# A change to a kernel

A Trainium2 kernel in Tile. Each change is traced through the code before it is run; then its result is given, and at the end why.

## The inputs

From the reference program:

~~~python
kernel_name = 'mk_adj_resnorm_d2_adj_512_70ba11'
def setup_inputs(seed: int = 0):
    np.random.seed(seed)
    _w = jnp.asarray
    def _rec_inputs():
        import jax
        import jax.numpy as jnp
        _gk = jax.random.key(seed)
        x = -0.0005207 + 1.001 * jax.random.normal(jax.random.fold_in(_gk, 1), (64, 256, 512), jnp.float32)
        _a = jax.random.bernoulli(jax.random.fold_in(_gk, 2), 0.0625, (64, 256, 256))
        _a = jnp.logical_or(_a, jnp.eye(256, dtype=bool))
        _af = _a.astype(jnp.float32)
        adj = _af
        _nm = jnp.ones((64, 256), dtype=bool)
        nodemask = _nm
        return x, adj, nodemask
    x, adj, nodemask = _rec_inputs()
    def _L0_gnn_setup():
        import jax, jax.numpy as jnp
        import numpy as np
        N = 4096
        F_IN = 512
        UNITS = 64
        HEADS = 8
        NEG_BIG = -10000000000.0
        key = jax.random.key(seed)
        ks = jax.random.split(key, 7)
        X = jax.random.normal(ks[0], (1, N, F_IN), dtype=jnp.float32)
        A = (jax.random.uniform(ks[1], (1, N, N)) < 0.008).astype(jnp.float32)
        A = jnp.maximum(A, jnp.eye(N, dtype=jnp.float32)[None])
        glorot = lambda k, shp: jax.random.uniform(k, shp, jnp.float32, -1.0, 1.0) * jnp.sqrt(6.0 / (shp[-2] + shp[-1]))
        W = glorot(ks[2], (HEADS, F_IN, UNITS))
        b = jnp.zeros((HEADS, UNITS), dtype=jnp.float32)
        a_self = glorot(ks[3], (HEADS, UNITS, 1))[..., 0]
        a_neigh = glorot(ks[4], (HEADS, UNITS, 1))[..., 0]
        return {'X': X, 'A': A, 'W': W, 'b': b, 'a_self': a_self, 'a_neigh': a_neigh}
    _L0_gnn_all = _L0_gnn_setup()
    _L0_gnn_in = {k: v for k, v in _L0_gnn_all.items() if k in ('W', 'b', 'a_self', 'a_neigh', )}
    del _L0_gnn_all
    def _L1_gnn_setup():
        import jax, jax.numpy as jnp
        import numpy as np
        HEADS = 8
        DIM_HEAD = 64
        LA = 0.33
        LD = 0.33
        LG = 0.33
        key = jax.random.key(seed)
        ks = jax.random.split(key, 6)
        B, N, D = (4, 1024, 512)
        inner = HEADS * DIM_HEAD
        x = jax.random.normal(ks[0], (B, N, D), jnp.float32)
        mask = jax.random.uniform(ks[1], (B, N)) < 0.9
        adjacency_mat = (jax.random.uniform(ks[2], (B, N, N)) < 0.05).astype(jnp.float32)
        distance_mat = jax.random.uniform(ks[3], (B, N, N), jnp.float32) * 5.0
        W_qkv = jax.random.normal(ks[4], (D, inner * 3), jnp.float32) * 0.02
        W_out = jax.random.normal(ks[5], (inner, D), jnp.float32) * 0.02
        b_out = jnp.zeros((D,), jnp.float32)
        return {'x': x, 'mask': mask, 'adjacency_mat': adjacency_mat, 'distance_mat': distance_mat, 'W_qkv': W_qkv, 'W_out': W_out, 'b_out': b_out}
    _L1_gnn_all = _L1_gnn_setup()
    _L1_gnn_in = {k: v for k, v in _L1_gnn_all.items() if k in ('W_qkv', 'W_out', 'b_out', )}
    del _L1_gnn_all
    return {
        "x": x,
        "adj": adj,
        "nodemask": nodemask,
        "L0_gnn_W": _L0_gnn_in["W"],
        "L0_gnn_b": _L0_gnn_in["b"],
        "L0_gnn_a_self": _L0_gnn_in["a_self"],
        "L0_gnn_a_neigh": _L0_gnn_in["a_neigh"],
        "L1_gnn_W_qkv": _L1_gnn_in["W_qkv"],
        "L1_gnn_W_out": _L1_gnn_in["W_out"],
        "L1_gnn_b_out": _L1_gnn_in["b_out"],
    }
~~~

## The kernel

This version passes the check below.

~~~python
from contextlib import ExitStack
import concourse.bass as bass
import concourse.tile as tile
from concourse import mybir
from concourse.masks import make_identity
from concourse._compat import with_exitstack
FT = mybir.dt.float32
U8 = mybir.dt.uint8
AF = mybir.ActivationFunctionType
ALU = mybir.AluOpType
AX = mybir.AxisListType
@with_exitstack
def kernel_body(
    ctx: ExitStack,
    tc: tile.TileContext,
    x: bass.AP,
    adj: bass.AP,
    nodemask: bass.AP,
    w0: bass.AP,
    b0: bass.AP,
    a_self: bass.AP,
    a_neigh: bass.AP,
    w_qkv: bass.AP,
    w_out: bass.AP,
    b_out: bass.AP,
    out: bass.AP,
):
    nc = tc.nc
    P = 128
    NB, N, F = x.shape
    H, _, U = w0.shape
    T = N // P
    C = F // P
    HG = H // 2
    UA = U + 1
    NEG = 1e10
    HIDE = 2.0**100
    TINY = 1e-30
    LA = 0.33
    L_BOTH = 0.33
    EPS = 1e-5
    consts = ctx.enter_context(tc.tile_pool(name="consts", bufs=1))
    io = ctx.enter_context(tc.tile_pool(name="io", bufs=3))
    work = ctx.enter_context(tc.tile_pool(name="work", bufs=2))
    small = ctx.enter_context(tc.tile_pool(name="small", bufs=4))
    dram = ctx.enter_context(
        tc.tile_pool(name="dram", bufs=3, space=bass.MemoryType.DRAM)
    )
    psum = ctx.enter_context(
        tc.tile_pool(name="psum", bufs=2, space=bass.MemoryType.PSUM)
    )
    def ps_tile(shape, tag, name):
        return psum.tile(shape, FT, tag=tag, name=name)
    X, ADJ, MROW = {}, {}, {}
    def load(b):
        X[b] = io.tile([P, T, F], FT, tag="x", name=f"x_{b}", bufs=3)
        nc.sync.dma_start(X[b], x[b].rearrange("(t p) f -> p t f", p=P))
        ADJ[b] = io.tile([P, T, N], FT, tag="adj", name=f"adj_{b}", bufs=3)
        nc.sync.dma_start(ADJ[b], adj[b].rearrange("(t p) n -> p t n", p=P))
        MROW[b] = io.tile([P, N], U8, tag="mask", name=f"mask_{b}", bufs=4)
        nc.sync.dma_start(MROW[b], nodemask[b].partition_broadcast(P))
    load(0)
    w0_sb = consts.tile([P, C, H, U], FT, name="w0_sb")
    for c in range(C):
        nc.sync.dma_start(
            w0_sb[:, c], w0[:, c * P : (c + 1) * P, :].rearrange("h p u -> p h u")
        )
    mask_sb = consts.tile([NB, N], U8, name="mask_sb")
    nc.sync.dma_start(mask_sb, nodemask)
    b0_bc = consts.tile([P, F], FT, name="b0_bc")
    nc.scalar.dma_start(b0_bc, b0.rearrange("h u -> (h u)").partition_broadcast(P))
    bo_bc = consts.tile([P, F], FT, name="bo_bc")
    nc.scalar.dma_start(bo_bc, b_out.partition_broadcast(P))
    wqkv_sb = consts.tile([P, C, 3, H, U], FT, name="wqkv_sb")
    for c in range(C):
        for s in range(3):
            nc.scalar.dma_start(
                wqkv_sb[:, c, s],
                w_qkv[c * P : (c + 1) * P, :].rearrange(
                    "p (h s u) -> p s h u", s=3, u=U
                )[:, s],
            )
    wo_sb = consts.tile([P, C, F], FT, name="wo_sb")
    nc.scalar.dma_start(wo_sb, w_out.rearrange("(c p) f -> p c f", p=P))
    ident = consts.tile([P, P], FT, name="ident")
    make_identity(nc, ident)
    eps = consts.tile([P, 1], FT, name="eps")
    nc.vector.memset(eps, EPS)
    neg = consts.tile([P, 1], FT, name="neg")
    nc.vector.memset(neg, -NEG)
    mhalf = consts.tile([P, T], FT, name="mhalf")
    nc.vector.memset(mhalf, -0.5)
    wa = consts.tile([P, C, 2, H], FT, name="wa")
    for s, a in enumerate((a_self, a_neigh)):
        a_bc = work.tile([P, H, U], FT, tag="oT", name=f"a_bc_{s}", bufs=1)
        nc.sync.dma_start(
            a_bc.rearrange("p h u -> p (h u)"),
            a.rearrange("h u -> (h u)").partition_broadcast(P),
        )
        for c in range(C):
            prod = work.tile([P, H, U], FT, tag="o", name=f"prod_{c}_{s}")
            nc.vector.tensor_mul(prod, w0_sb[:, c], a_bc)
            nc.vector.tensor_reduce(wa[:, c, s], prod, AX.X, ALU.add)
    for c in range(C):
        nc.vector.tensor_scalar_mul(wqkv_sb[:, c, 0], wqkv_sb[:, c, 0], U**-0.5)
    maskf = consts.tile([NB, N], FT, name="maskf")
    nc.vector.tensor_copy(maskf, mask_sb)
    pm = ps_tile([P, T, NB], "tr", "pm")
    for t in range(T):
        nc.tensor.transpose(
            pm[:, t, :], maskf[:, t * P : (t + 1) * P], ident[:NB, :NB]
        )
    hide = consts.tile([P, T, NB], FT, name="hide")
    nc.vector.tensor_scalar(hide, pm, -1.0, HIDE, op0=ALU.add, op1=ALU.mult)
    m33 = consts.tile([P, T, NB], FT, name="m33")
    nc.vector.tensor_scalar_mul(m33, pm, L_BOTH)
    mla = consts.tile([P, T, NB], FT, name="mla")
    nc.vector.tensor_scalar_mul(mla, pm, LA)
    def transposed(src, dst, b, what):
        def one(t):
            pt = ps_tile([P, C, P], "tr", f"pt_{what}_{b}_{t}")
            for c in range(C):
                nc.tensor.transpose(
                    pt[:, c, :], src[:, t, c * P : (c + 1) * P], ident
                )
            nc.scalar.copy(dst[:, :, t * P : (t + 1) * P], pt)
        return one
    def weighted(g, t, weights, v, b, what):
        av = ps_tile([P, HG, UA], "av", f"av_{what}_{b}_{g}_{t}")
        for k in range(HG):
            h = g * HG + k
            for j in range(T):
                nc.tensor.matmul(
                    av[:, k, :],
                    weights[h][:, j, t * P : (t + 1) * P],
                    v[:, j, h, :],
                    start=(j == 0),
                    stop=(j == T - 1),
                )
        return av
    def layernorm(dst, src, b, what):
        mv = small.tile([P, T, 2], FT, tag="mv", name=f"mv_{what}_{b}")
        for t in range(T):
            st = small.tile([P, 6], FT, tag="st", name=f"st_{what}_{b}_{t}")
            nc.vector.bn_stats(st, src[:, t, :])
            nc.vector.bn_aggr(mv[:, t, :], st)
        rstd = small.tile([P, T], FT, tag="rstd", name=f"rstd_{what}_{b}")
        nc.gpsimd.tensor_scalar_add(rstd, mv[:, :, 1], EPS)
        nc.gpsimd.tensor_tensor(rstd, rstd, mhalf, op=ALU.pow)
        for t in range(T):
            nc.vector.tensor_scalar(
                dst[:, t, :],
                src[:, t, :],
                mv[:, t, 0:1],
                rstd[:, t : t + 1],
                ALU.subtract,
                ALU.mult,
            )
    V0, GB, CCOL, AT, CT = {}, {}, {}, {}, {}
    def proj0(b):
        xT = work.tile([P, C, N], FT, tag="xT", name=f"xT_{b}")
        feat = work.tile([P, T, H, U], FT, tag="feat", name=f"feat_{b}", bufs=1)
        V0[b] = work.tile([P, T, H, UA], FT, tag="v0", name=f"v0_{b}")
        GB[b] = work.tile([P, H, N + 1], FT, tag="gb", name=f"gb_{b}")
        AT[b] = work.tile([P, T, N], FT, tag="at", name=f"at_{b}")
        CT[b] = work.tile([P, T, N], FT, tag="ct", name=f"ct_{b}", bufs=3)
        ecol = small.tile([P, T, 2, H], FT, tag="ecol", name=f"ecol_{b}", bufs=2)
        CCOL[b] = small.tile([P, T, H], FT, tag="ccol", name=f"ccol_{b}", bufs=2)
        wcol = small.tile([P, T, H], FT, tag="wcol", name=f"wcol_{b}", bufs=2)
        tr = transposed(X[b], xT, b, "x")
        def adjacency():
            pa = ps_tile([P, T, N], "tr", f"pa_{b}")
            for j in range(T):
                for t in range(T):
                    nc.tensor.transpose(
                        pa[:, j, t * P : (t + 1) * P],
                        ADJ[b][:, t, j * P : (j + 1) * P],
                        ident,
                    )
            far = work.tile([P, T, N], FT, tag="far", name=f"far_{b}", bufs=1)
            nc.scalar.activation(far, pa, AF.Exp, scale=-1.0)
            nc.scalar.activation(AT[b], pa, AF.Exp, bias=neg, scale=NEG)
            nc.vector.tensor_add(CT[b], pa, far)
            mrow = small.tile([P, N], FT, tag="mrow", name=f"mrow_{b}", bufs=2)
            nc.gpsimd.tensor_copy(mrow, MROW[b])
            for j in range(T):
                nc.vector.scalar_tensor_tensor(
                    CT[b][:, j, :],
                    CT[b][:, j, :],
                    m33[:, j, b : b + 1],
                    mrow,
                    op0=ALU.mult,
                    op1=ALU.mult,
                )
            nc.gpsimd.tensor_scalar(
                mrow, mrow, -LA / N, LA / N, op0=ALU.mult, op1=ALU.add
            )
            for j in range(T):
                nc.gpsimd.tensor_add(CT[b][:, j, :], CT[b][:, j, :], mrow)
        def logits():
            pe = ps_tile([P, T, 2 * H], "mm", f"pe_{b}")
            for t in range(T):
                for c in range(C):
                    nc.tensor.matmul(
                        pe[:, t, :],
                        xT[:, c, t * P : (t + 1) * P],
                        wa[:, c].rearrange("p s h -> p (s h)"),
                        start=(c == 0),
                        stop=(c == C - 1),
                    )
            nc.vector.tensor_copy(ecol.rearrange("p t s h -> p t (s h)"), pe)
        def rows():
            pr = ps_tile([H, 2, N], "tr", f"pr_{b}")
            for s in range(2):
                for t in range(T):
                    nc.tensor.transpose(
                        pr[:, s, t * P : (t + 1) * P], ecol[:, t, s, :], ident
                    )
            grow = small.tile([H, N + 1], FT, tag="grow", name=f"grow_{b}", bufs=2)
            nb = small.tile([H, 1], FT, tag="nb", name=f"nb_{b}", bufs=2)
            nc.vector.tensor_reduce(grow[:, N : N + 1], pr[:, 1, :], AX.X, ALU.max)
            nc.vector.tensor_scalar_mul(nb, grow[:, N : N + 1], -0.8)
            nc.scalar.activation(
                grow[:, :N], pr[:, 0, :], AF.Exp, bias=nb, scale=-0.8
            )
            nc.vector.tensor_scalar(
                grow[:, :N], grow[:, :N], 1.0, TINY, op0=ALU.min, op1=ALU.max
            )
            gs = dram.tile([H, N + 1], FT, tag="gs", name=f"gs_{b}")
            nc.sync.dma_start(gs, grow)
            nc.sync.dma_start(
                GB[b].rearrange("p h n -> p (h n)"),
                gs.rearrange("h n -> (h n)").partition_broadcast(P),
            )
            nd = small.tile([P, T, H], FT, tag="nd", name=f"nd_{b}", bufs=2)
            nc.vector.tensor_sub(
                nd,
                ecol[:, :, 1, :],
                GB[b][:, :, N].unsqueeze(1).to_broadcast([P, T, H]),
            )
            nc.scalar.activation(CCOL[b], nd, AF.Exp, scale=0.8)
            nc.scalar.activation(wcol, nd, AF.Exp, scale=0.2)
        def features(t):
            pf = ps_tile([P, F], "mm", f"pf_{b}_{t}")
            for c in range(C):
                nc.tensor.matmul(
                    pf,
                    xT[:, c, t * P : (t + 1) * P],
                    w0_sb[:, c].rearrange("p h u -> p (h u)"),
                    start=(c == 0),
                    stop=(c == C - 1),
                )
            nc.scalar.copy(feat[:, t].rearrange("p h u -> p (h u)"), pf)
            nc.gpsimd.tensor_mul(
                V0[b][:, t, :, :U],
                feat[:, t],
                wcol[:, t, :].unsqueeze(2).to_broadcast([P, H, U]),
            )
            nc.gpsimd.tensor_copy(V0[b][:, t, :, U], wcol[:, t, :])
        return [
            *(lambda t=t: tr(t) for t in range(T)),
            logits,
            adjacency,
            rows,
            *(lambda t=t: features(t) for t in range(T)),
        ]
    X1 = {}
    def attend0(b):
        o = work.tile([P, T, F], FT, tag="o", name=f"o0_{b}")
        X1[b] = io.tile([P, T, F], FT, tag="x1", name=f"x1_{b}", bufs=3)
        pT = {}
        def weights(h):
            pT[h] = work.tile([P, T, N], FT, tag="pT", name=f"pT_{b}_{h}", bufs=6)
            for j in range(T):
                nc.vector.scalar_tensor_tensor(
                    pT[h][:, j, :],
                    GB[b][:, h, :N],
                    CCOL[b][:, j, h : h + 1],
                    AT[b][:, j, :],
                    op0=ALU.max,
                    op1=ALU.mult,
                )
        def values(g, t):
            av = weighted(g, t, pT, V0[b], b, "h0")
            rec = small.tile([P, HG], FT, tag="rec", name=f"rec0_{b}_{g}_{t}")
            nc.vector.reciprocal(rec, av[:, :, U])
            s = slice(g * HG * U, (g + 1) * HG * U)
            nc.vector.tensor_mul(
                o[:, t, s].rearrange("p (h u) -> p h u", u=U),
                av[:, :, :U],
                rec.unsqueeze(2).to_broadcast([P, HG, U]),
            )
            nc.gpsimd.tensor_add(o[:, t, s], o[:, t, s], b0_bc[:, s])
        def end():
            for t in range(T):
                nc.vector.scalar_tensor_tensor(
                    o[:, t, :], o[:, t, :], 0.0, X[b][:, t, :], op0=ALU.max, op1=ALU.add
                )
            layernorm(X1[b], o, b, "l0")
            X.pop(b)
        steps = []
        for g in range(2):
            steps += [lambda h=h: weights(h) for h in range(g * HG, (g + 1) * HG)]
            steps += [lambda g=g, t=t: values(g, t) for t in range(T)]
        return steps + [end]
    QK, V1 = {}, {}
    def proj1(b):
        hT = work.tile([P, C, N], FT, tag="xT", name=f"hT_{b}")
        QK[b] = work.tile([P, HG, 2, N], FT, tag="qk", name=f"qk_{b}")
        V1[b] = work.tile([P, T, H, UA], FT, tag="v1", name=f"v1_{b}")
        tr = transposed(X1[b], hT, b, "h")
        def qk(g):
            pq = ps_tile([P, 2, N], "mm", f"pq_{b}_{g}")
            for s in range(2):
                for c in range(C):
                    nc.tensor.matmul(
                        pq[:, s, :],
                        wqkv_sb[:, c, s, 2 * g : 2 * g + 2, :].rearrange(
                            "p h u -> p (h u)"
                        ),
                        hT[:, c, :],
                        start=(c == 0),
                        stop=(c == C - 1),
                    )
            nc.scalar.copy(QK[b][:, g], pq)
        def values(t):
            pv = ps_tile([P, F], "mm", f"pv_{b}_{t}")
            for c in range(C):
                nc.tensor.matmul(
                    pv,
                    hT[:, c, t * P : (t + 1) * P],
                    wqkv_sb[:, c, 2].rearrange("p h u -> p (h u)"),
                    start=(c == 0),
                    stop=(c == C - 1),
                )
            nc.scalar.copy(
                V1[b][:, t, :, :U], pv.rearrange("p (h u) -> p h u", u=U)
            )
            nc.gpsimd.memset(V1[b][:, t, :, U], 1.0)
        return [
            *(lambda t=t: tr(t) for t in range(T)),
            *(lambda g=g: qk(g) for g in range(HG)),
            *(lambda t=t: values(t) for t in range(T)),
        ]
    def attend1(b):
        o = work.tile([P, T, F], FT, tag="o", name=f"o1_{b}")
        probs = {}
        def scores(g):
            pz = [ps_tile([P, T, N], "sc", f"pz_{b}_{2 * g + r}") for r in range(2)]
            for j in range(T):
                for r in range(2):
                    rows = slice(r * U, (r + 1) * U)
                    nc.tensor.matmul(
                        pz[r][:, j, :],
                        QK[b][rows, g, 1, j * P : (j + 1) * P],
                        QK[b][rows, g, 0, :],
                        start=True,
                        stop=True,
                    )
            for r in range(2):
                p = work.tile([P, T, N], FT, tag="p", name=f"p_{b}_{2 * g + r}", bufs=6)
                for j in range(T):
                    nc.scalar.activation(
                        p[:, j, :],
                        pz[r][:, j, :],
                        AF.Exp,
                        bias=hide[:, j, b : b + 1],
                    )
                probs[2 * g + r] = p
        def values(g, t):
            av = weighted(g, t, probs, V1[b], b, "h1")
            rec = small.tile([P, HG], FT, tag="rec", name=f"rec1_{b}_{g}_{t}")
            nc.vector.tensor_scalar_max(rec, av[:, :, U], TINY)
            nc.vector.reciprocal(rec, rec)
            nc.vector.tensor_scalar_mul(rec, rec, mla[:, t, b : b + 1])
            nc.vector.tensor_mul(
                o[:, t, g * HG * U : (g + 1) * HG * U].rearrange(
                    "p (h u) -> p h u", u=U
                ),
                av[:, :, :U],
                rec.unsqueeze(2).to_broadcast([P, HG, U]),
            )
        def rest(t):
            pc = ps_tile([P, H, U], "mm", f"pcv_{b}_{t}")
            for j in range(T):
                nc.tensor.matmul(
                    pc,
                    CT[b][:, j, t * P : (t + 1) * P],
                    V1[b][:, j, :, :U],
                    start=(j == 0),
                    stop=(j == T - 1),
                )
            nc.vector.tensor_add(
                o[:, t, :], pc.rearrange("p h u -> p (h u)"), o[:, t, :]
            )
        oT = work.tile([P, C, N], FT, tag="oT", name=f"oT_{b}", bufs=1)
        y = io.tile([P, T, F], FT, tag="y", name=f"y_{b}", bufs=2)
        tr = transposed(o, oT, b, "o")
        def residual():
            for t in range(T):
                nc.gpsimd.tensor_add(X1[b][:, t, :], X1[b][:, t, :], bo_bc)
        def project(t):
            po = ps_tile([P, F], "mm", f"po_{b}_{t}")
            for c in range(C):
                nc.tensor.matmul(
                    po,
                    oT[:, c, t * P : (t + 1) * P],
                    wo_sb[:, c, :],
                    start=(c == 0),
                    stop=(c == C - 1),
                )
            nc.vector.tensor_add(X1[b][:, t, :], po, X1[b][:, t, :])
        def end():
            layernorm(y, X1[b], b, "l1")
            nc.sync.dma_start(out[b].rearrange("(t p) f -> p t f", p=P), y)
        return [
            residual,
            lambda: scores(0),
            lambda: scores(1),
            lambda: scores(2),
            lambda: values(0, 0),
            lambda: values(0, 1),
            lambda: scores(3),
            lambda: values(1, 0),
            lambda: values(1, 1),
            *(lambda t=t: rest(t) for t in range(T)),
            *(lambda t=t: tr(t) for t in range(T)),
            *(lambda t=t: project(t) for t in range(T)),
            end,
        ]
    def together(one, two):
        n = len(one) + len(two)
        i = j = 0
        for _ in range(n):
            if j >= len(two) or (i < len(one) and i * len(two) <= j * len(one)):
                one[i]()
                i += 1
            else:
                two[j]()
                j += 1
    if NB > 1:
        load(1)
    together(proj0(0), [])
    for b in range(NB + 1):
        if b + 2 < NB:
            load(b + 2)
        together(
            attend0(b) if b < NB else [],
            proj1(b - 1) if b >= 1 else [],
        )
        together(
            attend1(b - 1) if b >= 1 else [],
            proj0(b + 1) if b + 1 < NB else [],
        )
_INS = [
    "x",
    "adj",
    "nodemask",
    "L0_gnn_W",
    "L0_gnn_b",
    "L0_gnn_a_self",
    "L0_gnn_a_neigh",
    "L1_gnn_W_qkv",
    "L1_gnn_W_out",
    "L1_gnn_b_out",
]
def kernel(**inputs):
    import numpy as _np
    import concourse.bacc as _bacc
    import concourse.tile as _tile
    from concourse import mybir as _mybir
    from concourse.bass_utils import run_bass_kernel_spmd as _run
    nc = _bacc.Bacc("TRN2", target_bir_lowering=False, num_devices=1)
    arrays, args = {}, []
    for name in _INS:
        a = _np.ascontiguousarray(inputs[name])
        if a.dtype == _np.bool_:
            a = a.view(_np.uint8)
        arrays[f"in_{name}_dram"] = a
        args.append(
            nc.dram_tensor(
                f"in_{name}_dram",
                a.shape,
                _mybir.dt.from_np(a.dtype),
                kind="ExternalInput",
            ).ap()
        )
    args.append(
        nc.dram_tensor(
            "out_0_dram", inputs["x"].shape, _mybir.dt.float32, kind="ExternalOutput"
        ).ap()
    )
    with _tile.TileContext(nc) as tc:
        kernel_body(tc, *args)
    r = _run(nc, [arrays], core_ids=[0])
    return r.results[0]["out_0_dram"]
~~~

## The check

Each version is built for the chip and then run in the instruction-level simulator with its race detector on. The run must end, and the outputs must be finite and agree with the reference within bounds. A version can fail by a data race, a semaphore race, a deadlock, NaN or inf, wrong values, a read of memory that it has not written, or a refusal by the build. The simulator fills memory that was never written with NaN and refuses most reads of bytes that still belong to an earlier tile. Tile gives a tile its slot at its first write; tiles of one tag take their slots in the order in which the code first writes them, while other ready work may be reordered; a deadlock over slots is found when the kernel is built.

## Change 1, to the kernel above

~~~diff
--- before.py
+++ after.py
@@ -50,7 +50,7 @@
         tc.tile_pool(name="psum", bufs=2, space=bass.MemoryType.PSUM)
     )
     def ps_tile(shape, tag, name):
-        return psum.tile(shape, FT, tag=tag, name=name)
+        return psum.tile(shape, FT, tag=tag, name=name, bufs=1 if tag == "sc" else 2)
     X, ADJ, MROW = {}, {}, {}
     def load(b):
         X[b] = io.tile([P, T, F], FT, tag="x", name=f"x_{b}", bufs=3)
@@ -251,6 +251,7 @@
                     stop=(c == C - 1),
                 )
             nc.scalar.copy(feat[:, t].rearrange("p h u -> p (h u)"), pf)
+        def scaled(t):
             nc.gpsimd.tensor_mul(
                 V0[b][:, t, :, :U],
                 feat[:, t],
@@ -258,11 +259,14 @@
             )
             nc.gpsimd.tensor_copy(V0[b][:, t, :, U], wcol[:, t, :])
         return [
-            *(lambda t=t: tr(t) for t in range(T)),
-            logits,
-            adjacency,
-            rows,
-            *(lambda t=t: features(t) for t in range(T)),
+            (0.5, lambda: tr(0)),
+            (0.5, lambda: tr(1)),
+            (1.8, logits),
+            (3.5, lambda: features(0)),
+            (0.5, rows),
+            (0.5, adjacency),
+            (3.5, lambda: features(1)),
+            *((0, lambda t=t: scaled(t)) for t in range(T)),
         ]
     X1 = {}
     def attend0(b):
@@ -300,9 +304,9 @@
             X.pop(b)
         steps = []
         for g in range(2):
-            steps += [lambda h=h: weights(h) for h in range(g * HG, (g + 1) * HG)]
-            steps += [lambda g=g, t=t: values(g, t) for t in range(T)]
-        return steps + [end]
+            steps += [(0, lambda h=h: weights(h)) for h in range(g * HG, (g + 1) * HG)]
+            steps += [(1.8, lambda g=g, t=t: values(g, t)) for t in range(T)]
+        return steps + [(0, end)]
     QK, V1 = {}, {}
     def proj1(b):
         hT = work.tile([P, C, N], FT, tag="xT", name=f"hT_{b}")
@@ -337,36 +341,32 @@
                 V1[b][:, t, :, :U], pv.rearrange("p (h u) -> p h u", u=U)
             )
             nc.gpsimd.memset(V1[b][:, t, :, U], 1.0)
-        return [
-            *(lambda t=t: tr(t) for t in range(T)),
-            *(lambda g=g: qk(g) for g in range(HG)),
-            *(lambda t=t: values(t) for t in range(T)),
-        ]
-    def attend1(b):
+        steps = [(0.5, lambda t=t: tr(t)) for t in range(T)]
+        steps += [(3.5, lambda g=g: qk(g)) for g in range(HG)]
+        return steps, [(3.5, lambda t=t: values(t)) for t in range(T)]
+    def attend1(b, before):
         o = work.tile([P, T, F], FT, tag="o", name=f"o1_{b}")
+        cv = work.tile([P, T, F], FT, tag="cv", name=f"cv_{b}", bufs=1)
         probs = {}
         def scores(g):
-            pz = [ps_tile([P, T, N], "sc", f"pz_{b}_{2 * g + r}") for r in range(2)]
+            pz = ps_tile([P, 2, T, N], "sc", f"pz_{b}_{g}")
             for j in range(T):
                 for r in range(2):
                     rows = slice(r * U, (r + 1) * U)
                     nc.tensor.matmul(
-                        pz[r][:, j, :],
+                        pz[:, r, j, :],
                         QK[b][rows, g, 1, j * P : (j + 1) * P],
                         QK[b][rows, g, 0, :],
                         start=True,
                         stop=True,
                     )
+            p = work.tile([P, 2, T, N], FT, tag="p", name=f"p_{b}_{g}", bufs=3)
+            for j in range(T):
+                nc.scalar.activation(
+                    p[:, :, j, :], pz[:, :, j, :], AF.Exp, bias=hide[:, j, b : b + 1]
+                )
             for r in range(2):
-                p = work.tile([P, T, N], FT, tag="p", name=f"p_{b}_{2 * g + r}", bufs=6)
-                for j in range(T):
-                    nc.scalar.activation(
-                        p[:, j, :],
-                        pz[r][:, j, :],
-                        AF.Exp,
-                        bias=hide[:, j, b : b + 1],
-                    )
-                probs[2 * g + r] = p
+                probs[2 * g + r] = p[:, r]
         def values(g, t):
             av = weighted(g, t, probs, V1[b], b, "h1")
             rec = small.tile([P, HG], FT, tag="rec", name=f"rec1_{b}_{g}_{t}")
@@ -390,9 +390,9 @@
                     start=(j == 0),
                     stop=(j == T - 1),
                 )
-            nc.vector.tensor_add(
-                o[:, t, :], pc.rearrange("p h u -> p (h u)"), o[:, t, :]
-            )
+            nc.scalar.copy(cv[:, t, :], pc.rearrange("p h u -> p (h u)"))
+        def combine(t):
+            nc.gpsimd.tensor_add(o[:, t, :], o[:, t, :], cv[:, t, :])
         oT = work.tile([P, C, N], FT, tag="oT", name=f"oT_{b}", bufs=1)
         y = io.tile([P, T, F], FT, tag="y", name=f"y_{b}", bufs=2)
         tr = transposed(o, oT, b, "o")
@@ -414,42 +414,46 @@
             layernorm(y, X1[b], b, "l1")
             nc.sync.dma_start(out[b].rearrange("(t p) f -> p t f", p=P), y)
         return [
-            residual,
-            lambda: scores(0),
-            lambda: scores(1),
-            lambda: scores(2),
-            lambda: values(0, 0),
-            lambda: values(0, 1),
-            lambda: scores(3),
-            lambda: values(1, 0),
-            lambda: values(1, 1),
-            *(lambda t=t: rest(t) for t in range(T)),
-            *(lambda t=t: tr(t) for t in range(T)),
-            *(lambda t=t: project(t) for t in range(T)),
-            end,
+            (0, residual),
+            (0.9, lambda: scores(0)),
+            before[0],
+            (0.9, lambda: scores(1)),
+            before[1],
+            (0.9, lambda: scores(2)),
+            (1.8, lambda: values(0, 0)),
+            (1.8, lambda: values(0, 1)),
+            (0.9, lambda: scores(3)),
+            *((1.7, lambda t=t: rest(t)) for t in range(T)),
+            (1.8, lambda: values(1, 0)),
+            (1.8, lambda: values(1, 1)),
+            *((0, lambda t=t: combine(t)) for t in range(T)),
+            *((0.5, lambda t=t: tr(t)) for t in range(T)),
+            *((3.5, lambda t=t: project(t)) for t in range(T)),
+            (0, end),
         ]
-    def together(one, two):
-        n = len(one) + len(two)
-        i = j = 0
-        for _ in range(n):
-            if j >= len(two) or (i < len(one) and i * len(two) <= j * len(one)):
-                one[i]()
-                i += 1
-            else:
-                two[j]()
-                j += 1
+    def together(*streams):
+        at = [0] * len(streams)
+        done = [0.0] * len(streams)
+        whole = [sum(w for w, _ in s) or 1.0 for s in streams]
+        while any(a < len(s) for a, s in zip(at, streams)):
+            k = min(
+                (k for k, s in enumerate(streams) if at[k] < len(s)),
+                key=lambda k: (done[k] + streams[k][at[k]][0] / 2) / whole[k],
+            )
+            weight, step = streams[k][at[k]]
+            step()
+            done[k] += weight
+            at[k] += 1
     if NB > 1:
         load(1)
-    together(proj0(0), [])
+    together(proj0(0))
     for b in range(NB + 1):
         if b + 2 < NB:
             load(b + 2)
+        first, then = proj1(b - 1) if b >= 1 else ([], [])
+        together(attend0(b) if b < NB else [], first)
         together(
-            attend0(b) if b < NB else [],
-            proj1(b - 1) if b >= 1 else [],
-        )
-        together(
-            attend1(b - 1) if b >= 1 else [],
+            attend1(b - 1, then) if b >= 1 else [],
             proj0(b + 1) if b + 1 < NB else [],
         )
 _INS = [
~~~

### Trace

1. Hunks in order.
- `ps_tile`: the `sc` tag gets `bufs=1`, every other tag 2.
- `proj0`: `features` is split into `features` and `scaled`. The steps become weighted and are reordered as tr, tr, logits, features(0), rows, adjacency, features(1), scaled ×2.
- `attend0`: weights only, same order.
- `proj1`: returns two lists, and `values` moves to the second stage.
- `attend1`: a new tag `cv`; `pz` becomes `[P, 2, T, N]`; `p` becomes `[P, 2, T, N]` with 3 slots; `rest` copies to `cv`; a new `combine`; steps reordered.
- `together`: weighted choice over any number of streams.
- Main loop: `proj1` is called before `attend0`.

2. PSUM space. T=2, N=256, C=4, H=8, U=64. `pz` is 2·2·256·4 = 4096 B, which is two banks, in one slot. `tr` tiles are at most 2048 B with two slots, so 2 banks. `mm` is 2048 B ×2, so 2 banks. `av` is 4·65·4 = 1040 B, padded to a bank, ×2, so 2 banks. The total is 8 of 8 banks, as before.

3. Does any row-tile pair now share a bank? `QK[b][rows, g, 1, ...]` uses rows 0–63 for r=0 and 64–127 for r=1, so two row tiles may run together. The Trainium skill's PSUM page warns that different row tiles must not write one bank at once. `pz[:, r, j, :]` starts at byte r·2048 + j·1024. So r=0 fills bytes 0–2047 (first bank) and r=1 fills 2048–4095 (second bank). The next group reuses the same banks with the same r mapping. One matmul writes 1024 B inside one bank. Closed by the index order `r, j`.

4. Accumulation flags. Each score matmul has `start=True, stop=True`, with no later accumulation. The j=1 start clears bits in its bank but not the j=0 data. Harmless.

5. Activation operands. `pz[:, :, j, :]` is 128 × 2 (step 512 elements) × 256, crossing two banks. The Trainium skill's advanced-details page says one instruction may read several banks. The free size of 512 is below ScalarE's PSUM limit, and the output `p[:, :, j, :]` is SBUF with the same shape. The bias `hide[:, j, b : b + 1]` is one column and does not depend on r, so merging both heads keeps the values. Could ACT at j=0 read a bank while PE writes j=1? All four matmuls precede the activations in the code and lie in the same banks of the same tensor, so the bank-level tracker serialises them.

6. Head mapping. `probs[2 * g + r] = p[:, r]` gives `[P, T, N]`. `weighted` indexes `weights[h][:, j, t * P : ...]`, a slice of a slice, as `.rearrange(...)[:, s]` already does on a view. Heads 2g and 2g+1 match the `QK` row halves.

7. Slots of `p`: 3 × 4096 B. For one b, groups 0, 1, 2 take slots 0, 1, 2. `values(0, 0)` and `values(0, 1)` read heads 0–3, i.e. groups 0 and 1. Then `scores(3)` takes slot 0, whose last readers are already written. `values(1, ·)` read groups 2 and 3 (slots 2, 0). Next b: group 0 takes slot 1, group 1 slot 2, group 2 slot 0, all with earlier readers. Is there a cycle with the single `sc` slot? `pz` for group 3 waits only on ACT of group 2, and ACT of group 3 waits on the two `values` steps, which need neither. No cycle.

8. Reordered `proj0`. `scaled` reads `wcol`, written in `rows`, and `feat`, written in `features(t)`; both come earlier in the list. `rows` reads `ecol` from `logits`, earlier. `adjacency` uses `ADJ` and constants only. `feat` has one slot: both `scaled` steps of b end before the next batch's `features(0)`. The `tr` tiles of `rows` and `adjacency` are consumed inside their own step, so swapping them leaves none held.

9. `proj1` split. `then` has T=2 entries, matching `before[0]` and `before[1]`. These run after `scores(0)` and `scores(1)`, ahead of `values(0, 0)`, the first reader of `V1`. `hT` lives longer: tag `xT`, two slots, sequence xT_0 (0), xT_1 (1), hT_0 (0), xT_2 (1), hT_1 (0). xT_2 is first written while hT_0 is still read, but it takes the slot of xT_1, whose readers (`logits`, `features` of batch 1) lie in the preceding iteration. hT_1 is written one iteration after hT_0's last reader. At the last trip, b=64, `proj0` is absent and hT_63 takes slot 0 after hT_62. No deadlock.

10. `residual` changes `X1` in place. Remaining readers of the old value would be the `tr` steps of `proj1`; those stay in `first`, run before. The deferred `values` read `hT`, not `X1`.

11. `cv`. `rest(t)` writes `cv[:, t, :]` by ScalarE from `pc`, 512 floats of one bank. `combine(t)` is on GpSimd with `o` and `cv`, both SBUF, so PSUM is not touched by it. Before `combine`, `o` has both halves from `values(0, t)` and `values(1, t)`. `tr` follows. The sum is the same two terms. One slot: the next batch's `rest` follows this batch's `combine`. `rest` reads `CT`, three slots for batches b−1, b, b+1, unchanged.

12. SBUF total, since `cv` adds 4096 B.
- consts 48736.
- io 12288+6144+1024+12288+8192 = 39936.
- work: oT 4096, o 8192, xT 8192, feat 4096, v0 8320, gb 16448, at 4096, ct 6144, far 2048, pT 12288, qk 16384, v1 8320, p 12288, cv 4096 = 115008.
- small with 32 B padding: 128·3+256+128·2+2048+2112+64+128+128 = 5376.

Sum 209056 against about 208 KiB: about 3,800 B spare. Fits, not by much.

13. `together`. An empty list gives `whole` 1.0 and is filtered out. Each stream's order is kept; zero-weight steps still advance `at`. The two streams of each call share no data: `attend0(b)` against `proj1(b-1)`, and `attend1(b-1)` against `proj0(b+1)`. Shared pool tags are `xT` in stage two (step 9) and PSUM `tr`, `mm`, `av`, where each tile is filled and drained within one step. The `o` tag sequence o0_1, o1_0, o0_2, o1_1 still alternates after the earlier reader.

14. Weighing. No ordering, slot, shape or value fault was found. The riskiest new access is the two-bank `pz` with two row tiles, closed by `pz[:, r, j, :]` placing each r in its own bank. The residual risk is the SBUF margin of under 4 KiB. The forecast is a pass.

Verdict before the run: it passes the check (chance of passing: 90 in 100).

### Result

The version passed the check. It also gave the right result on a Trainium2 chip.

## Why change 1 passed

A near version read memory that it had not written, or went out of bounds:

~~~text
RuntimeError: Attempt to read data for sbuf tensor wcol_0_173 (id: 45) accessed memory that's uninitialized
~~~

From that version to this one:

~~~diff
--- before.py
+++ after.py
@@ -252,4 +252,5 @@
                 )
             nc.scalar.copy(feat[:, t].rearrange("p h u -> p (h u)"), pf)
+        def scaled(t):
             nc.gpsimd.tensor_mul(
                 V0[b][:, t, :, :U],
@@ -266,4 +267,5 @@
             (0.5, adjacency),
             (3.5, lambda: features(1)),
+            *((0, lambda t=t: scaled(t)) for t in range(T)),
         ]
     X1 = {}
~~~

Before the change, `features` read `wcol`, but `rows` stood ahead of both `features` steps in the list. The change places `(3.5, lambda: features(0))` ahead of `(0.5, rows)`, and `nc.scalar.activation(wcol, nd, AF.Exp, scale=0.2)` sits in `rows`. This is the easiest place to break.

The line `def scaled(t):` cuts the two GpSimd instructions that read `wcol` out of `features`. The line `*((0, lambda t=t: scaled(t)) for t in range(T)),` then runs them last, after `rows` and both `features` steps. `features(0)` keeps only the matmuls and the copy into `feat`, and needs no `wcol`.

The near version has the same new order without those two lines. There `nc.gpsimd.tensor_mul` in `features(0)` reads `wcol` before any instruction writes it, and the message names `wcol_0_173`, batch 0's tile. The deciding rule comes from the code and the message: Tile orders a read only behind writes already written in the code, so a reader placed ahead of the first write of its tile reads bytes that this tile has not written, here for batch 0 bytes that nothing has written.

The other risk, two row tiles in one PSUM bank, is closed by `pz[:, r, j, :]`: r = 0 covers bytes 0 to 2047 and r = 1 covers 2048 to 4095.

The trace in hindsight. Step 8 decided it: `scaled` comes after `rows` and `features(t)`, exactly what the near version lacked. The same step is false in "`adjacency` uses `ADJ` and constants only": `nc.gpsimd.tensor_copy(mrow, MROW[b])` also reads `MROW[b]`, which `load(b)` fills earlier, so the order still holds.

Step 9 is false in "hT_63 takes slot 0 after hT_62": `proj0` is absent already at b = 63, so no xT lies between these two tiles. By the trace's own alternation hT_62 holds slot 0 and hT_63 takes slot 1, last held by xT_63; still no deadlock.

Step 13 is false in "Shared pool tags are `xT` in stage two (step 9) and PSUM `tr`, `mm`, `av`": in neither call do both streams use `av`; only `attend0` and `attend1` do.

Step 12 recounts to 209056 bytes, with about 3,800 spare. The result settles that the space suffices.

To carry over. When a Tile change moves a step ahead of another in a Python step list, list every tile that the moved step reads and find its writer earlier in the new order. If one is missing, check that the reading instructions were split off and placed after the writer.
